# First-pair id broadcast moved to TensorE matmuls into idle PSUM banks, with evacuation copies reordered and the last pair's schedule rearranged

A Trainium2 kernel in raw Bass, reviewed for correctness before it was run.

## The reference

~~~python
import numpy as np
import jax
import jax.numpy as jnp
def _softmax(x, axis=-1):
    return jax.nn.softmax(x, axis=axis)
def _gelu(x):
    return jax.nn.gelu(x, approximate=True)
def _silu(x):
    return jax.nn.silu(x)
def _sigmoid(x):
    return jax.nn.sigmoid(x)
def _layernorm(x, axis=-1, eps=1e-05):
    m = jnp.mean(x, axis=axis, keepdims=True)
    v = jnp.var(x, axis=axis, keepdims=True)
    return (x - m) / jnp.sqrt(v + eps)
def _scatter_add(tgt, idx, src, axis=0):
    return tgt.at[idx].add(src)
def _segment_sum(src, seg, n):
    return jax.ops.segment_sum(src, seg, n)
kernel_name = 'mk_dlrm_tower_d1_rec_r8_f699b3'
def setup_inputs(seed: int=0):
    np.random.seed(seed)
    _w = jnp.asarray
    def _rec_inputs():
        import jax
        import jax.numpy as jnp
        _tk = jax.random.key(seed)
        dense_ctx = jax.random.normal(jax.random.fold_in(_tk, 190), (2048, 16), jnp.float32)
        ids = jnp.stack([jax.random.randint(jax.random.fold_in(_tk, 200 + f), (2048,), 0, v, jnp.int32) for f, v in enumerate([125000, 12500, 12500, 1000, 12500, 1000, 12500, 1000, 1000, 12500, 1250, 1000, 12500, 1000, 1000, 1000, 1250, 12500, 1250, 12500, 12500, 1250, 1000, 1000, 1000, 1000, 1000])], axis=1)
        tbl_0 = 0.05 * jax.random.normal(jax.random.fold_in(_tk, 500 + 0), (125000, 128), jnp.float32)
        tbl_1 = 0.05 * jax.random.normal(jax.random.fold_in(_tk, 500 + 1), (12500, 128), jnp.float32)
        tbl_2 = 0.05 * jax.random.normal(jax.random.fold_in(_tk, 500 + 2), (12500, 128), jnp.float32)
        tbl_3 = 0.05 * jax.random.normal(jax.random.fold_in(_tk, 500 + 3), (1000, 128), jnp.float32)
        tbl_4 = 0.05 * jax.random.normal(jax.random.fold_in(_tk, 500 + 4), (12500, 128), jnp.float32)
        tbl_5 = 0.05 * jax.random.normal(jax.random.fold_in(_tk, 500 + 5), (1000, 128), jnp.float32)
        tbl_6 = 0.05 * jax.random.normal(jax.random.fold_in(_tk, 500 + 6), (12500, 128), jnp.float32)
        tbl_7 = 0.05 * jax.random.normal(jax.random.fold_in(_tk, 500 + 7), (1000, 128), jnp.float32)
        tbl_8 = 0.05 * jax.random.normal(jax.random.fold_in(_tk, 500 + 8), (1000, 128), jnp.float32)
        tbl_9 = 0.05 * jax.random.normal(jax.random.fold_in(_tk, 500 + 9), (12500, 128), jnp.float32)
        tbl_10 = 0.05 * jax.random.normal(jax.random.fold_in(_tk, 500 + 10), (1250, 128), jnp.float32)
        tbl_11 = 0.05 * jax.random.normal(jax.random.fold_in(_tk, 500 + 11), (1000, 128), jnp.float32)
        tbl_12 = 0.05 * jax.random.normal(jax.random.fold_in(_tk, 500 + 12), (12500, 128), jnp.float32)
        tbl_13 = 0.05 * jax.random.normal(jax.random.fold_in(_tk, 500 + 13), (1000, 128), jnp.float32)
        tbl_14 = 0.05 * jax.random.normal(jax.random.fold_in(_tk, 500 + 14), (1000, 128), jnp.float32)
        tbl_15 = 0.05 * jax.random.normal(jax.random.fold_in(_tk, 500 + 15), (1000, 128), jnp.float32)
        tbl_16 = 0.05 * jax.random.normal(jax.random.fold_in(_tk, 500 + 16), (1250, 128), jnp.float32)
        tbl_17 = 0.05 * jax.random.normal(jax.random.fold_in(_tk, 500 + 17), (12500, 128), jnp.float32)
        tbl_18 = 0.05 * jax.random.normal(jax.random.fold_in(_tk, 500 + 18), (1250, 128), jnp.float32)
        tbl_19 = 0.05 * jax.random.normal(jax.random.fold_in(_tk, 500 + 19), (12500, 128), jnp.float32)
        tbl_20 = 0.05 * jax.random.normal(jax.random.fold_in(_tk, 500 + 20), (12500, 128), jnp.float32)
        tbl_21 = 0.05 * jax.random.normal(jax.random.fold_in(_tk, 500 + 21), (1250, 128), jnp.float32)
        tbl_22 = 0.05 * jax.random.normal(jax.random.fold_in(_tk, 500 + 22), (1000, 128), jnp.float32)
        tbl_23 = 0.05 * jax.random.normal(jax.random.fold_in(_tk, 500 + 23), (1000, 128), jnp.float32)
        tbl_24 = 0.05 * jax.random.normal(jax.random.fold_in(_tk, 500 + 24), (1000, 128), jnp.float32)
        tbl_25 = 0.05 * jax.random.normal(jax.random.fold_in(_tk, 500 + 25), (1000, 128), jnp.float32)
        tbl_26 = 0.05 * jax.random.normal(jax.random.fold_in(_tk, 500 + 26), (1000, 128), jnp.float32)
        _rk = jax.random.fold_in(_tk, 7)
        W_top1 = 0.0521996 * jax.random.normal(jax.random.fold_in(_tk, 801), (367, 512), jnp.float32)
        W_top2 = 0.0441942 * jax.random.normal(jax.random.fold_in(_tk, 802), (512, 256), jnp.float32)
        W_top3 = 0.0625 * jax.random.normal(jax.random.fold_in(_tk, 803), (256, 1), jnp.float32)
        b_top1 = jnp.zeros((512,), jnp.float32)
        b_top2 = jnp.zeros((256,), jnp.float32)
        return (dense_ctx, ids, tbl_0, tbl_1, tbl_2, tbl_3, tbl_4, tbl_5, tbl_6, tbl_7, tbl_8, tbl_9, tbl_10, tbl_11, tbl_12, tbl_13, tbl_14, tbl_15, tbl_16, tbl_17, tbl_18, tbl_19, tbl_20, tbl_21, tbl_22, tbl_23, tbl_24, tbl_25, tbl_26, W_top1, b_top1, W_top2, b_top2, W_top3)
    dense_ctx, ids, tbl_0, tbl_1, tbl_2, tbl_3, tbl_4, tbl_5, tbl_6, tbl_7, tbl_8, tbl_9, tbl_10, tbl_11, tbl_12, tbl_13, tbl_14, tbl_15, tbl_16, tbl_17, tbl_18, tbl_19, tbl_20, tbl_21, tbl_22, tbl_23, tbl_24, tbl_25, tbl_26, W_top1, b_top1, W_top2, b_top2, W_top3 = _rec_inputs()
    def _L0_rec_setup():
        import jax, jax.numpy as jnp
        import numpy as np
        NUM_FEATURES = 27
        EMBED_DIM = 128
        BATCH = 4096
        key = jax.random.key(seed)
        inputs = jax.random.normal(key, (BATCH, NUM_FEATURES, EMBED_DIM), dtype=jnp.float32)
        return {'inputs': inputs}
    _L0_rec_all = _L0_rec_setup()
    _L0_rec_in = {k: v for k, v in _L0_rec_all.items() if k in ()}
    del _L0_rec_all
    return {'dense_ctx': dense_ctx, 'ids': ids, 'tbl_0': tbl_0, 'tbl_1': tbl_1, 'tbl_2': tbl_2, 'tbl_3': tbl_3, 'tbl_4': tbl_4, 'tbl_5': tbl_5, 'tbl_6': tbl_6, 'tbl_7': tbl_7, 'tbl_8': tbl_8, 'tbl_9': tbl_9, 'tbl_10': tbl_10, 'tbl_11': tbl_11, 'tbl_12': tbl_12, 'tbl_13': tbl_13, 'tbl_14': tbl_14, 'tbl_15': tbl_15, 'tbl_16': tbl_16, 'tbl_17': tbl_17, 'tbl_18': tbl_18, 'tbl_19': tbl_19, 'tbl_20': tbl_20, 'tbl_21': tbl_21, 'tbl_22': tbl_22, 'tbl_23': tbl_23, 'tbl_24': tbl_24, 'tbl_25': tbl_25, 'tbl_26': tbl_26, 'W_top1': W_top1, 'b_top1': b_top1, 'W_top2': W_top2, 'b_top2': b_top2, 'W_top3': W_top3}
def reference(dense_ctx, ids, tbl_0, tbl_1, tbl_2, tbl_3, tbl_4, tbl_5, tbl_6, tbl_7, tbl_8, tbl_9, tbl_10, tbl_11, tbl_12, tbl_13, tbl_14, tbl_15, tbl_16, tbl_17, tbl_18, tbl_19, tbl_20, tbl_21, tbl_22, tbl_23, tbl_24, tbl_25, tbl_26, W_top1, b_top1, W_top2, b_top2, W_top3):
    import jax
    import jax.numpy as jnp
    def _L0_rec_ref(inputs):
        import jax, jax.numpy as jnp
        import numpy as np
        NUM_FEATURES = 27
        EMBED_DIM = 128
        BATCH = 4096
        interactions = jnp.einsum('bnd,bmd->bnm', inputs, inputs)
        n = inputs.shape[1]
        i, j = jnp.triu_indices(n, k=1)
        return interactions[:, i, j]
    e = jnp.stack([tbl_0[ids[:, 0]], tbl_1[ids[:, 1]], tbl_2[ids[:, 2]], tbl_3[ids[:, 3]], tbl_4[ids[:, 4]], tbl_5[ids[:, 5]], tbl_6[ids[:, 6]], tbl_7[ids[:, 7]], tbl_8[ids[:, 8]], tbl_9[ids[:, 9]], tbl_10[ids[:, 10]], tbl_11[ids[:, 11]], tbl_12[ids[:, 12]], tbl_13[ids[:, 13]], tbl_14[ids[:, 14]], tbl_15[ids[:, 15]], tbl_16[ids[:, 16]], tbl_17[ids[:, 17]], tbl_18[ids[:, 18]], tbl_19[ids[:, 19]], tbl_20[ids[:, 20]], tbl_21[ids[:, 21]], tbl_22[ids[:, 22]], tbl_23[ids[:, 23]], tbl_24[ids[:, 24]], tbl_25[ids[:, 25]], tbl_26[ids[:, 26]]], axis=1)
    z = _L0_rec_ref(e)
    z = z.reshape(z.shape[0], -1)
    h = jnp.concatenate([z, dense_ctx], axis=1)
    h = jnp.maximum(h @ W_top1 + b_top1, 0.0)
    h = jnp.maximum(h @ W_top2 + b_top2, 0.0)
    y = h @ W_top3
    return y
_drawn_inputs = setup_inputs
def setup_inputs(seed=0):
    import zlib
    import numpy as np
    out = dict(_drawn_inputs(seed))
    spreads = {'b_top1': (0.0, 0.1), 'b_top2': (0.0, 0.1)}
    factors = {}
    for name, (base, spread) in spreads.items():
        noise = np.random.default_rng([zlib.crc32(name.encode()), seed]).standard_normal(out[name].shape)
        drawn = base * np.exp(spread * noise) if base else spread * noise
        out[name] = jnp.asarray(drawn.astype(out[name].dtype))
    for name, factor in factors.items():
        out[name] = (out[name] * factor).astype(out[name].dtype)
    return out
~~~

## The kernel before

This version passed the check below.

~~~python
from contextlib import ExitStack
import numpy as np
import concourse.bass as bass
from concourse import mybir
F32 = mybir.dt.float32
F32R = mybir.dt.float32r
I32 = mybir.dt.int32
ALU = mybir.AluOpType
ACT = mybir.ActivationFunctionType
P = 128
BATCH = 2048
NF = 27
DIM = 128
DENSE = 16
HID1, HID2 = 512, 256
M1, M2 = HID1 // P, HID2 // P
TILES = 2
PAIR = TILES * P
PAIRS = BATCH // PAIR
VOCAB_ONEHOT = 1000
ROWS = 125
ROWS_PER = VOCAB_ONEHOT // ROWS
ONEHOT = [3, 5, 7, 8, 11, 13, 14, 15, 22, 23]
GATHERED = [f for f in range(NF) if f not in ONEHOT]
NG, NO = len(GATHERED), len(ONEHOT)
SLOT_FEATURE = GATHERED + ONEHOT
ONEHOT_RING = 3
IDS_HALVES = ((0, NO // 2), (NO // 2, NO))
EMB_BANKS = 3
LOOKUPS_A_BANK = 2
TURNS_A_BANK = 4
LOOKUP_BANKS = -(-NO // LOOKUPS_A_BANK)
TURN_BANKS = -(-NG // TURNS_A_BANK)
PAIR_BANKS = LOOKUP_BANKS + TILES * TURN_BANKS
FIRST_LOOKUP_BANKS = 3
HALVES, ABREAST = 2, 2
QUARTERS = HALVES * ABREAST
GROUPS = P // QUARTERS
GRAM_COLS = ABREAST * NF
HALF_ROWS = P // HALVES
GRAM_PART = HALF_ROWS + GRAM_COLS
GROUPS_A_BANK = 8
GRAM_BANKS = 2
TILE_GRAMS = GROUPS // GROUPS_A_BANK
PAIR_GRAMS = TILES * TILE_GRAMS
RUN = TILES * GROUPS
SHIFTS = 14
FIRSTS = NF - 1
STEP_FIRSTS = (9, 9, 8)
STEPS = len(STEP_FIRSTS)
DENSE_PART = 96
MLP_CHUNKS = M1 + M2 + 1
STAGES = 4
NQ = P
QUAD = 1
DENSE_COLUMN = (STEPS - 1) * P + DENSE_PART
def product_place(first, shift):
    step = min(first // STEP_FIRSTS[0], STEPS - 1)
    place = (shift - 1) * STEP_FIRSTS[step] + first - step * STEP_FIRSTS[0]
    if step == STEPS - 1 and place >= DENSE_PART:
        place += DENSE
    return step, place
def folded_pairs():
    seen, out = set(), []
    for first in range(FIRSTS):
        for shift in range(1, SHIFTS + 1):
            row, other = divmod(first * NF + first + shift, NF)
            pair = frozenset((row, other))
            if pair in seen:
                continue
            seen.add(pair)
            step, place = product_place(first, shift)
            slot = row if place >= row else row - NF
            out.append((step * P + place - slot, slot, other))
    assert len(out) == NF * (NF - 1) // 2
    return out
def build(nc, dense_t, ids_rows, ids_onehot, gathered_tables, onehot_tables, w1, w2, w3, b1, b2, out):
    with ExitStack() as ctx:
        def sb(name, shape, dt=F32):
            return ctx.enter_context(nc.sbuf_tensor(name, shape, dt))
        def sem(name):
            return ctx.enter_context(nc.semaphore(name))
        def bank(name):
            return ctx.enter_context(nc.psum_tensor(name, [P, 512], F32))
        idx = sb("idx", [P, PAIRS, TILES * NG], I32)
        ids_b = sb("ids_b", [P, NO, PAIR], I32)
        rows = sb("rows", [P, TILES, NG, DIM])
        emb = sb("emb", [P, TILES, P, NF])
        gram = sb("gram", [P, ABREAST, NF, RUN])
        z = sb("z", [P, STEPS, PAIR])
        table_hi = sb("table_hi", [P, NO, ROWS_PER, DIM], F32R)
        table_lo = sb("table_lo", [P, NO, ROWS_PER, DIM], F32R)
        onehot = sb("onehot", [P, ONEHOT_RING, ROWS_PER, PAIR], F32R)
        row_id_i = sb("row_id_i", [P, ROWS_PER], I32)
        ident = sb("ident", [P, P])
        w1_sb = sb("w1_sb", [P, STEPS, HID1])
        w2_sb = sb("w2_sb", [P, M1, HID2])
        w3_sb = sb("w3_sb", [P, M2])
        b1_sb = sb("b1_sb", [P, M1])
        b2_sb = sb("b2_sb", [P, M2])
        dense = sb("dense", [P, BATCH])
        h1 = sb("h1", [P, M1, PAIR])
        h2 = sb("h2", [P, M2, PAIR])
        y = sb("y", [1, 2, PAIR])
        products = nc.dram_tensor("products", (2, NF, NF, QUARTERS, RUN), F32)
        part = ROWS_PER * DIM
        gram_flat = gram[:, :, :, :].rearrange("p s j g -> p (s j g)")
        stages = [gram_flat[0:ROWS, k * part:(k + 1) * part] for k in range(STAGES - 1)]
        stages.append(h1[0:ROWS, :, :].rearrange("p m b -> p (m b)"))
        emb_ps = [bank(f"emb_ps{i}") for i in range(EMB_BANKS)]
        gram_ps = [bank(f"gram_ps{i}") for i in range(GRAM_BANKS)]
        mlp_ps = [bank(f"mlp_ps{i}") for i in range(2)]
        row_id = bank("row_id")
        idx_loaded = [sem(f"idx_loaded{i}") for i in range(2)]
        ids_first = [sem(f"ids_first{i}") for i in range(NO)]
        ids_loaded = [sem(f"ids_loaded{i}") for i in range(len(IDS_HALVES))]
        table_loaded = [sem(f"table_loaded{i}") for i in range(NO)]
        weights_loaded = sem("weights_loaded")
        dense_loaded = sem("dense_loaded")
        dense_placed = sem("dense_placed")
        gathered = [[sem(f"gathered{t}_{i}") for i in range(TURN_BANKS)] for t in range(TILES)]
        ident_steps = sem("ident_steps")
        table_rounded = sem("table_rounded")
        table_split = sem("table_split")
        cleared = sem("cleared")
        onehot_ready = sem("onehot_ready")
        looked_up = sem("looked_up")
        turned = sem("turned")
        emb_taken = sem("emb_taken")
        gram_full = sem("gram_full")
        gram_taken = sem("gram_taken")
        products_out = sem("products_out")
        z_loaded = sem("z_loaded")
        mlp_full = sem("mlp_full")
        mlp_taken = sem("mlp_taken")
        y_stored = [sem(f"y_stored{i}") for i in range(2)]
        Z_LOADS = STEPS + 1
        TABLE_PARTS = ((0, 120), (120, ROWS))
        def turn_bank(n):
            return n * TURNS_A_BANK, min(TURNS_A_BANK, NG - n * TURNS_A_BANK)
        def turns_before(p, t, n=0):
            return (p * TILES + t) * TURN_BANKS + n
        def lookups_by(p, n):
            return p * NO + min((n + 1) * LOOKUPS_A_BANK, NO)
        def emb_bank(p, n):
            return p * PAIR_BANKS + n
        def lookup_bank(p, n):
            return n + TURN_BANKS if p == 0 and n >= FIRST_LOOKUP_BANKS else n
        def tile_bank(p, t, n):
            return (FIRST_LOOKUP_BANKS if p == 0 and t == 0 else LOOKUP_BANKS + t * TURN_BANKS) + n
        def tile_end(t):
            return LOOKUP_BANKS + (t + 1) * TURN_BANKS
        block = ctx.enter_context(nc.Block())
        @block.sync
        def _(sp):
            def load_ids(p, half):
                k0, k1 = IDS_HALVES[half]
                sp.dma_start(ids_b[:, k0:k1, :],
                             ids_onehot[k0:k1, p * PAIR:(p + 1) * PAIR].partition_broadcast(P)
                             ).then_inc(ids_loaded[half], 16)
            def load_table(n):
                if n >= STAGES:
                    sp.wait_ge(table_split, n - STAGES + 1)
                table = onehot_tables[n].rearrange("(p j) d -> p (j d)", j=ROWS_PER)
                for p0, p1 in TABLE_PARTS:
                    sp.dma_start(stages[n % STAGES][p0:p1, :], table[p0:p1, :]).then_inc(table_loaded[n], 16)
            def store_products(p):
                sp.wait_ge(gram_taken, (p + 1) * PAIR_GRAMS)
                for q in range(QUARTERS):
                    half, s = divmod(q, ABREAST)
                    row = half * HALF_ROWS + s * NF
                    sp.dma_start(products[p % 2, :, :, q, :], gram[row:row + NF, s, :, :]).then_inc(products_out, 16)
            def entries(p, step, shift0, shift1):
                first = step * STEP_FIRSTS[0]
                offset = (p % 2) * NF * NF * PAIR + (first * (NF + 1) + shift0) * PAIR
                return bass.AP(products, offset, [[PAIR, shift1 - shift0], [(NF + 1) * PAIR, STEP_FIRSTS[step]],
                                                  [1, PAIR]])
            def load_z(p):
                if p > 0:
                    sp.wait_ge(mlp_full, (p - 1) * MLP_CHUNKS + M1)
                sp.wait_ge(products_out, (p + 1) * QUARTERS * 16)
                for step in range(STEPS - 1):
                    n = STEP_FIRSTS[step] * SHIFTS
                    sp.dma_start(z[0:n, step, :], entries(p, step, 1, SHIFTS + 1)).then_inc(z_loaded, 16)
                split = 1 + DENSE_PART // STEP_FIRSTS[-1]
                sp.dma_start(z[0:DENSE_PART, STEPS - 1, :], entries(p, STEPS - 1, 1, split)).then_inc(z_loaded, 16)
                sp.dma_start(z[DENSE_PART + DENSE:P, STEPS - 1, :],
                             entries(p, STEPS - 1, split, SHIFTS + 1)).then_inc(z_loaded, 16)
            def store_y(p):
                sp.wait_ge(mlp_taken, (p + 1) * MLP_CHUNKS)
                sp.dma_start(out[p * PAIR:(p + 1) * PAIR, :].rearrange("n o -> o n"), y[:, p % 2, :]
                             ).then_inc(y_stored[p % 2], 16)
            sp.dma_start(idx[:, 0, :], ids_rows[0, :, :]).then_inc(idx_loaded[0], 16)
            for n in range(NO):
                load_table(n)
                sp.dma_start(ids_b[:, n, :], ids_onehot[n, 0:PAIR].partition_broadcast(P)).then_inc(ids_first[n], 16)
            sp.dma_start(idx[:, 1:PAIRS, :], ids_rows[1:PAIRS, :, :].rearrange("a p f -> p a f")
                         ).then_inc(idx_loaded[1], 16)
            for dst, src in ((w1_sb, w1), (w2_sb, w2), (w3_sb, w3), (b1_sb, b1), (b2_sb, b2)):
                sp.dma_start(dst[:], src).then_inc(weights_loaded, 16)
            sp.dma_start(dense[DENSE_PART:DENSE_PART + DENSE, :], dense_t).then_inc(dense_loaded, 16)
            for p in range(PAIRS + 1):
                if p > 0:
                    store_products(p - 1)
                    load_z(p - 1)
                if p + 1 < PAIRS:
                    for half, (_, k1) in enumerate(IDS_HALVES):
                        sp.wait_ge(onehot_ready, p * NO + k1)
                        load_ids(p + 1, half)
                if p > 0:
                    store_y(p - 1)
            for par in range(2):
                sp.wait_ge(y_stored[par], 16 * (PAIRS // 2))
        @block.gpsimd
        def _(pool):
            nc.gpsimd.memset(ident[:], 0.0).then_inc(ident_steps, 1)
            nc.gpsimd.iota(row_id_i[:], pattern=[[1, ROWS_PER]], base=0,
                           channel_multiplier=ROWS_PER).then_inc(ident_steps, 1)
            pool.wait_ge(ident_steps, 2)
            nc.gpsimd.affine_select(out=ident[:], in_=ident[:], compare_op=ALU.not_equal, fill=1.0,
                                    base=0, pattern=[[-1, P]], channel_multiplier=1).then_inc(ident_steps, 1)
            for p in range(PAIRS):
                if p < 2:
                    pool.wait_ge(idx_loaded[p], 16)
                for t in range(TILES):
                    for n in range(TURN_BANKS):
                        if p > 0:
                            pool.wait_ge(turned, turns_before(p - 1, t, n + 1))
                        first, size = turn_bank(n)
                        for f in range(first, first + size):
                            col = t * NG + f
                            pool.indirect_dma_start(
                                out=rows[:, t, f, :], out_offset=None, in_=gathered_tables[f],
                                in_offset=bass.IndirectOffsetOnAxis(ap=idx[:, p, col:col + 1], axis=0),
                            ).then_inc(gathered[t][n], 16)
        @block.tensor
        def _(pe):
            def free_emb_bank(p, n):
                b = emb_bank(p, n)
                if b >= EMB_BANKS:
                    pe.wait_ge(emb_taken, b - EMB_BANKS + 1)
                return emb_ps[b % EMB_BANKS]
            def look_up(p, n):
                ps = free_emb_bank(p, lookup_bank(p, n))
                for k in range(n * LOOKUPS_A_BANK, min((n + 1) * LOOKUPS_A_BANK, NO)):
                    c0 = k % LOOKUPS_A_BANK * PAIR
                    if p == 0:
                        pe.wait_ge(table_split, k + 1)
                    pe.wait_ge(onehot_ready, p * NO + k + 1)
                    slot = (p * NO + k) % ONEHOT_RING
                    for j in range(ROWS_PER):
                        nc.tensor.matmul(ps[:, c0:c0 + PAIR], table_hi[0:ROWS, k, j, :], onehot[0:ROWS, slot, j, :],
                                         start=j == 0, stop=False)
                        last = nc.tensor.matmul(ps[:, c0:c0 + PAIR], table_lo[0:ROWS, k, j, :],
                                                onehot[0:ROWS, slot, j, :], start=False, stop=j == ROWS_PER - 1)
                    last.then_inc(looked_up, 1)
            def turn(p, t):
                for n in range(TURN_BANKS):
                    ps = free_emb_bank(p, tile_bank(p, t, n))
                    first, size = turn_bank(n)
                    pe.wait_ge(gathered[t][n], (p + 1) * 16 * size)
                    for f in range(size):
                        last = nc.tensor.transpose(ps[:, f * P:(f + 1) * P], rows[:, t, first + f, :], ident[:])
                    last.then_inc(turned, 1)
            def gram_products(p, t):
                pe.wait_ge(emb_taken, emb_bank(p, tile_end(t)))
                for i in range(TILE_GRAMS):
                    a = p * PAIR_GRAMS + t * TILE_GRAMS + i
                    if a >= GRAM_BANKS:
                        pe.wait_ge(gram_taken, a - GRAM_BANKS + 1)
                    ps = gram_ps[a % GRAM_BANKS]
                    for b in range(GROUPS_A_BANK):
                        group = i * GROUPS_A_BANK + b
                        for half in range(HALVES):
                            first = group * QUARTERS + half * ABREAST
                            samples = emb[:, t, first:first + ABREAST, :].rearrange("d s f -> d (s f)")
                            last = nc.tensor.matmul(
                                ps[half * HALF_ROWS:half * HALF_ROWS + GRAM_COLS, b * GRAM_COLS:(b + 1) * GRAM_COLS],
                                samples, samples, start=True, stop=True)
                    last.then_inc(gram_full, 1)
            def free_mlp_bank(chunk):
                if chunk >= 2:
                    pe.wait_ge(mlp_taken, chunk - 1)
                return mlp_ps[chunk % 2]
            def layer1(p):
                pe.wait_ge(dense_placed, p + 1)
                pe.wait_ge(z_loaded, (p + 1) * Z_LOADS * 16)
                for m in range(M1):
                    ps = free_mlp_bank(p * MLP_CHUNKS + m)
                    for s in range(STEPS):
                        k = P if s == STEPS - 1 else STEP_FIRSTS[s] * SHIFTS
                        last = nc.tensor.matmul(ps[:, 0:PAIR], w1_sb[0:k, s, m * P:(m + 1) * P], z[0:k, s, :],
                                                start=s == 0, stop=s == STEPS - 1)
                    last.then_inc(mlp_full, 1)
            def layer2(p):
                pe.wait_ge(mlp_taken, p * MLP_CHUNKS + M1)
                for m in range(M2):
                    ps = free_mlp_bank(p * MLP_CHUNKS + M1 + m)
                    for k in range(M1):
                        last = nc.tensor.matmul(ps[:, 0:PAIR], w2_sb[:, k, m * P:(m + 1) * P], h1[:, k, :],
                                                start=k == 0, stop=k == M1 - 1)
                    last.then_inc(mlp_full, 1)
            def layer3(p):
                pe.wait_ge(mlp_taken, p * MLP_CHUNKS + M1 + M2)
                ps = free_mlp_bank(p * MLP_CHUNKS + M1 + M2)
                for k in range(M2):
                    last = nc.tensor.matmul(ps[0:1, 0:PAIR], w3_sb[:, k:k + 1], h2[:, k, :],
                                            start=k == 0, stop=k == M2 - 1)
                last.then_inc(mlp_full, 1)
            pe.wait_ge(ident_steps, 3)
            pe.wait_ge(cleared, 1)
            for p in range(PAIRS + 1):
                if p < PAIRS:
                    for n in range(LOOKUP_BANKS):
                        if p == 0 and n == FIRST_LOOKUP_BANKS:
                            turn(p, 0)
                        look_up(p, n)
                    if p > 0:
                        turn(p, 0)
                if p > 0:
                    if p == 1:
                        pe.wait_ge(weights_loaded, 5 * 16)
                    layer1(p - 1)
                if p < PAIRS:
                    turn(p, 1)
                if p > 0:
                    layer2(p - 1)
                if p < PAIRS:
                    gram_products(p, 0)
                if p > 0:
                    layer3(p - 1)
                if p < PAIRS:
                    gram_products(p, 1)
        @block.vector
        def _(dve):
            def make_onehot(p, k):
                seq = p * NO + k
                half = 0 if k < IDS_HALVES[0][1] else 1
                if p == 0:
                    dve.wait_ge(ids_first[k], 16)
                else:
                    dve.wait_ge(ids_loaded[half], p * 16)
                if seq >= ONEHOT_RING:
                    dve.wait_ge(looked_up, seq - ONEHOT_RING + 1)
                nc.vector.tensor_tensor(
                    onehot[0:ROWS, seq % ONEHOT_RING, :, :],
                    ids_b[0:ROWS, k, :].unsqueeze(1).broadcast_to([ROWS, ROWS_PER, PAIR]),
                    row_id[0:ROWS, 0:ROWS_PER].unsqueeze(2).broadcast_to([ROWS, ROWS_PER, PAIR]),
                    ALU.is_equal).then_inc(onehot_ready, 1)
            for i in range(GRAM_BANKS):
                last = nc.vector.memset(gram_ps[i][:, :], 0.0)
            last.then_inc(cleared, 1)
            dve.wait_ge(ident_steps, 2)
            nc.vector.tensor_copy(row_id[:, 0:ROWS_PER], row_id_i[:]).then_inc(cleared, 1)
            dve.wait_ge(cleared, 2)
            for n in range(NO):
                dve.wait_ge(table_loaded[n], 16 * len(TABLE_PARTS))
                dve.wait_ge(table_rounded, n + 1)
                nc.vector.tensor_tensor(table_lo[0:ROWS, n, :, :].rearrange("p j d -> p (j d)"), stages[n % STAGES],
                                        table_hi[0:ROWS, n, :, :].rearrange("p j d -> p (j d)").bitcast(F32),
                                        ALU.subtract).then_inc(table_split, 1)
                make_onehot(0, n)
            for p in range(1, PAIRS):
                for k in range(NO):
                    make_onehot(p, k)
        @block.scalar
        def _(act):
            def round_table(n):
                act.wait_ge(table_loaded[n], 16 * len(TABLE_PARTS))
                nc.scalar.copy(table_hi[0:ROWS, n, :, :].rearrange("p j d -> p (j d)"), stages[n % STAGES]
                               ).then_inc(table_rounded, 1)
            def take_lookups(p, n):
                act.wait_ge(looked_up, lookups_by(p, n))
                k0 = n * LOOKUPS_A_BANK
                size = min(LOOKUPS_A_BANK, NO - k0)
                slot = NG + k0
                nc.scalar.copy(emb[:, :, :, slot:slot + size].rearrange("d t b f -> d f (t b)"),
                               emb_ps[emb_bank(p, lookup_bank(p, n)) % EMB_BANKS][:, 0:size * PAIR].rearrange("d (f b) -> d f b", f=size)
                               ).then_inc(emb_taken, 1)
            def take_turned(p, t):
                for n in range(TURN_BANKS):
                    act.wait_ge(turned, turns_before(p, t, n + 1))
                    first, size = turn_bank(n)
                    ps = emb_ps[emb_bank(p, tile_bank(p, t, n)) % EMB_BANKS]
                    nc.scalar.copy(emb[:, t, :, first:first + size].rearrange("d b f -> d f b"),
                                   ps[:, 0:size * P].rearrange("d (f b) -> d f b", f=size)).then_inc(emb_taken, 1)
            def take_gram(p, t):
                if t == 0 and p > 0:
                    act.wait_ge(products_out, p * QUARTERS * 16)
                for i in range(TILE_GRAMS):
                    a = p * PAIR_GRAMS + t * TILE_GRAMS + i
                    act.wait_ge(gram_full, a + 1)
                    g0 = t * GROUPS + i * GROUPS_A_BANK
                    nc.scalar.copy(
                        gram[0:GRAM_PART, :, :, g0:g0 + GROUPS_A_BANK].rearrange("r s j g -> r g (s j)"),
                        gram_ps[a % GRAM_BANKS][0:GRAM_PART, 0:GROUPS_A_BANK * GRAM_COLS].rearrange(
                            "r (g c) -> r g c", c=GRAM_COLS)).then_inc(gram_taken, 1)
            def take_layer1(p):
                for m in range(M1):
                    chunk = p * MLP_CHUNKS + m
                    act.wait_ge(mlp_full, chunk + 1)
                    nc.scalar.activation(h1[:, m, :], mlp_ps[chunk % 2][:, 0:PAIR], ACT.Relu,
                                         bias=b1_sb[:, m:m + 1]).then_inc(mlp_taken, 1)
            def take_layer2(p):
                for m in range(M2):
                    chunk = p * MLP_CHUNKS + M1 + m
                    act.wait_ge(mlp_full, chunk + 1)
                    nc.scalar.activation(h2[:, m, :], mlp_ps[chunk % 2][:, 0:PAIR], ACT.Relu,
                                         bias=b2_sb[:, m:m + 1]).then_inc(mlp_taken, 1)
            def take_layer3(p):
                chunk = p * MLP_CHUNKS + M1 + M2
                act.wait_ge(mlp_full, chunk + 1)
                if p >= 2:
                    act.wait_ge(y_stored[p % 2], p // 2 * 16)
                nc.scalar.copy(y[:, p % 2, :].rearrange("o (g q) -> o q g", q=QUARTERS),
                               mlp_ps[chunk % 2][0:1, 0:PAIR].rearrange("o (q g) -> o q g", q=QUARTERS)
                               ).then_inc(mlp_taken, 1)
            def place_dense(p):
                if p == 0:
                    act.wait_ge(dense_loaded, 16)
                nc.scalar.copy(z[DENSE_PART:DENSE_PART + DENSE, STEPS - 1, :].rearrange("d (q g) -> d q g", q=QUARTERS),
                               dense[DENSE_PART:DENSE_PART + DENSE, p * PAIR:(p + 1) * PAIR].rearrange(
                                   "d (g q) -> d q g", q=QUARTERS)).then_inc(dense_placed, 1)
            ahead = EMB_BANKS * LOOKUPS_A_BANK
            for n in range(ahead):
                round_table(n)
            for p in range(PAIRS + 1):
                if p < PAIRS:
                    for n in range(LOOKUP_BANKS):
                        if p == 0 and n == FIRST_LOOKUP_BANKS:
                            take_turned(p, 0)
                        take_lookups(p, n)
                        if p == 0:
                            for k in range(ahead + n * LOOKUPS_A_BANK, min(ahead + (n + 1) * LOOKUPS_A_BANK, NO)):
                                round_table(k)
                    if p > 0:
                        take_turned(p, 0)
                if p > 0:
                    take_layer1(p - 1)
                if p < PAIRS:
                    place_dense(p)
                    take_turned(p, 1)
                if p > 0:
                    take_layer2(p - 1)
                if p < PAIRS:
                    if p == 0:
                        act.wait_ge(table_split, NO)
                    take_gram(p, 0)
                if p > 0:
                    take_layer3(p - 1)
                if p < PAIRS:
                    take_gram(p, 1)
def layer1_layout(w):
    laid = np.zeros((STEPS, P, HID1), w.dtype)
    for c, row, other in folded_pairs():
        i, j = sorted((SLOT_FEATURE[row], SLOT_FEATURE[other]))
        n = i * NF - i * (i + 1) // 2 + (j - i - 1)
        laid[c // NQ, (c % NQ) * QUAD + row] = w[n]
    q = DENSE_COLUMN % NQ
    laid[DENSE_COLUMN // NQ, q * QUAD:q * QUAD + DENSE] = w[NF * (NF - 1) // 2:]
    return laid.transpose(1, 0, 2)
def kernel(**inputs):
    import concourse.bacc as bacc
    from concourse.bass_utils import run_bass_kernel_spmd
    a = {k: np.asarray(v) for k, v in inputs.items()}
    ids = a["ids"]
    nc = bacc.Bacc("TRN2", target_bir_lowering=False, num_devices=1)
    arrays = {}
    def dram(name, array):
        arrays[name] = np.ascontiguousarray(array)
        return nc.dram_tensor(name, arrays[name].shape, mybir.dt.from_np(arrays[name].dtype),
                              kind="ExternalInput").ap()
    out = nc.dram_tensor("out", (BATCH, 1), F32, kind="ExternalOutput").ap()
    build(
        nc,
        dram("dense_t", a["dense_ctx"].T),
        dram("ids_rows", ids[:, GATHERED].reshape(PAIRS, TILES, P, NG).transpose(0, 2, 1, 3)
             .reshape(PAIRS, P, TILES * NG)),
        dram("ids_onehot", ids[:, ONEHOT].T),
        [dram(f"tbl_{f}_rows", a[f"tbl_{f}"]) for f in GATHERED],
        [dram(f"tbl_{f}_rows", a[f"tbl_{f}"]) for f in ONEHOT],
        dram("w1", layer1_layout(a["W_top1"])),
        dram("w2", a["W_top2"].reshape(M1, P, HID2).transpose(1, 0, 2)),
        dram("w3", a["W_top3"].reshape(M2, P).T),
        dram("b1", a["b_top1"].reshape(M1, P).T),
        dram("b2", a["b_top2"].reshape(M2, P).T),
        out,
    )
    r = run_bass_kernel_spmd(nc, [arrays], core_ids=[0])
    return r.results[0]["out"]
~~~

## The change

The first pair's ten one-hot id rows are loaded by one small DMA instead of ten partition-broadcast DMAs. VectorE converts them to fp32, and TensorE spreads each row over 125 partitions with a selector matmul into the still idle gram and MLP banks, from which VectorE builds the one-hots. ScalarE's evacuation copies now walk their destinations along the contiguous direction. The last pair's transposes and gram products run before the previous pair's MLP, so that its products are ready sooner.

~~~diff
--- before.py
+++ after.py
@@ -106,14 +106,19 @@
         part = ROWS_PER * DIM
         gram_flat = gram[:, :, :, :].rearrange("p s j g -> p (s j g)")
         stages = [gram_flat[0:ROWS, k * part:(k + 1) * part] for k in range(STAGES - 1)]
         stages.append(h1[0:ROWS, :, :].rearrange("p m b -> p (m b)"))
+        first_ids_i = z[0:NO, 0, :].bitcast(I32)
+        first_ids = z[0:NO, 1, :]
         emb_ps = [bank(f"emb_ps{i}") for i in range(EMB_BANKS)]
         gram_ps = [bank(f"gram_ps{i}") for i in range(GRAM_BANKS)]
         mlp_ps = [bank(f"mlp_ps{i}") for i in range(2)]
         row_id = bank("row_id")
+        spread_ps = [ps[:, c0:c0 + PAIR] for ps in (*gram_ps, *mlp_ps) for c0 in (0, PAIR)]
         idx_loaded = [sem(f"idx_loaded{i}") for i in range(2)]
-        ids_first = [sem(f"ids_first{i}") for i in range(NO)]
+        ids_first = sem("ids_first")
+        ids_first_f = sem("ids_first_f")
+        ids_spread = sem("ids_spread")
         ids_loaded = [sem(f"ids_loaded{i}") for i in range(len(IDS_HALVES))]
         table_loaded = [sem(f"table_loaded{i}") for i in range(NO)]
         weights_loaded = sem("weights_loaded")
         dense_loaded = sem("dense_loaded")
@@ -190,11 +195,11 @@
                 sp.wait_ge(mlp_taken, (p + 1) * MLP_CHUNKS)
                 sp.dma_start(out[p * PAIR:(p + 1) * PAIR, :].rearrange("n o -> o n"), y[:, p % 2, :]
                              ).then_inc(y_stored[p % 2], 16)
             sp.dma_start(idx[:, 0, :], ids_rows[0, :, :]).then_inc(idx_loaded[0], 16)
+            sp.dma_start(first_ids_i, ids_onehot[:, 0:PAIR]).then_inc(ids_first, 16)
             for n in range(NO):
                 load_table(n)
-                sp.dma_start(ids_b[:, n, :], ids_onehot[n, 0:PAIR].partition_broadcast(P)).then_inc(ids_first[n], 16)
             sp.dma_start(idx[:, 1:PAIRS, :], ids_rows[1:PAIRS, :, :].rearrange("a p f -> p a f")
                          ).then_inc(idx_loaded[1], 16)
             for dst, src in ((w1_sb, w1), (w2_sb, w2), (w3_sb, w3), (b1_sb, b1), (b2_sb, b2)):
                 sp.dma_start(dst[:], src).then_inc(weights_loaded, 16)
@@ -306,61 +311,79 @@
                 for k in range(M2):
                     last = nc.tensor.matmul(ps[0:1, 0:PAIR], w3_sb[:, k:k + 1], h2[:, k, :],
                                             start=k == 0, stop=k == M2 - 1)
                 last.then_inc(mlp_full, 1)
+            def spread_ids(k):
+                nc.tensor.matmul(spread_ps[k % len(spread_ps)][0:ROWS, :],
+                                 ident[0:NO, k:k + 1].broadcast_to([NO, ROWS]), first_ids,
+                                 start=True, stop=True).then_inc(ids_spread, 1)
             pe.wait_ge(ident_steps, 3)
             pe.wait_ge(cleared, 1)
+            pe.wait_ge(ids_first_f, 1)
+            for k in range(len(spread_ps)):
+                spread_ids(k)
             for p in range(PAIRS + 1):
                 if p < PAIRS:
                     for n in range(LOOKUP_BANKS):
                         if p == 0 and n == FIRST_LOOKUP_BANKS:
                             turn(p, 0)
                         look_up(p, n)
+                        if p == 0 and n == 0:
+                            for k in range(len(spread_ps), NO):
+                                spread_ids(k)
                     if p > 0:
                         turn(p, 0)
+                if p == PAIRS - 1:
+                    turn(p, 1)
+                    gram_products(p, 0)
+                    gram_products(p, 1)
                 if p > 0:
                     if p == 1:
                         pe.wait_ge(weights_loaded, 5 * 16)
                     layer1(p - 1)
-                if p < PAIRS:
+                if p < PAIRS - 1:
                     turn(p, 1)
                 if p > 0:
                     layer2(p - 1)
-                if p < PAIRS:
+                if p < PAIRS - 1:
                     gram_products(p, 0)
                 if p > 0:
                     layer3(p - 1)
-                if p < PAIRS:
+                if p < PAIRS - 1:
                     gram_products(p, 1)
         @block.vector
         def _(dve):
             def make_onehot(p, k):
                 seq = p * NO + k
                 half = 0 if k < IDS_HALVES[0][1] else 1
                 if p == 0:
-                    dve.wait_ge(ids_first[k], 16)
+                    dve.wait_ge(ids_spread, k + 1)
+                    ids = spread_ps[k % len(spread_ps)][0:ROWS, :]
                 else:
                     dve.wait_ge(ids_loaded[half], p * 16)
+                    ids = ids_b[0:ROWS, k, :]
                 if seq >= ONEHOT_RING:
                     dve.wait_ge(looked_up, seq - ONEHOT_RING + 1)
                 nc.vector.tensor_tensor(
                     onehot[0:ROWS, seq % ONEHOT_RING, :, :],
-                    ids_b[0:ROWS, k, :].unsqueeze(1).broadcast_to([ROWS, ROWS_PER, PAIR]),
+                    ids.unsqueeze(1).broadcast_to([ROWS, ROWS_PER, PAIR]),
                     row_id[0:ROWS, 0:ROWS_PER].unsqueeze(2).broadcast_to([ROWS, ROWS_PER, PAIR]),
                     ALU.is_equal).then_inc(onehot_ready, 1)
             for i in range(GRAM_BANKS):
                 last = nc.vector.memset(gram_ps[i][:, :], 0.0)
             last.then_inc(cleared, 1)
+            dve.wait_ge(ids_first, 16)
+            nc.vector.tensor_copy(first_ids, first_ids_i).then_inc(ids_first_f, 1)
             dve.wait_ge(ident_steps, 2)
             nc.vector.tensor_copy(row_id[:, 0:ROWS_PER], row_id_i[:]).then_inc(cleared, 1)
             dve.wait_ge(cleared, 2)
             for n in range(NO):
+                make_onehot(0, n)
                 dve.wait_ge(table_loaded[n], 16 * len(TABLE_PARTS))
                 dve.wait_ge(table_rounded, n + 1)
                 nc.vector.tensor_tensor(table_lo[0:ROWS, n, :, :].rearrange("p j d -> p (j d)"), stages[n % STAGES],
                                         table_hi[0:ROWS, n, :, :].rearrange("p j d -> p (j d)").bitcast(F32),
                                         ALU.subtract).then_inc(table_split, 1)
-                make_onehot(0, n)
             for p in range(1, PAIRS):
                 for k in range(NO):
                     make_onehot(p, k)
         @block.scalar
@@ -373,29 +396,29 @@
                 act.wait_ge(looked_up, lookups_by(p, n))
                 k0 = n * LOOKUPS_A_BANK
                 size = min(LOOKUPS_A_BANK, NO - k0)
                 slot = NG + k0
-                nc.scalar.copy(emb[:, :, :, slot:slot + size].rearrange("d t b f -> d f (t b)"),
-                               emb_ps[emb_bank(p, lookup_bank(p, n)) % EMB_BANKS][:, 0:size * PAIR].rearrange("d (f b) -> d f b", f=size)
+                nc.scalar.copy(emb[:, :, :, slot:slot + size].rearrange("d t b f -> d (t b) f"),
+                               emb_ps[emb_bank(p, lookup_bank(p, n)) % EMB_BANKS][:, 0:size * PAIR].rearrange("d (f b) -> d b f", f=size)
                                ).then_inc(emb_taken, 1)
             def take_turned(p, t):
                 for n in range(TURN_BANKS):
                     act.wait_ge(turned, turns_before(p, t, n + 1))
                     first, size = turn_bank(n)
                     ps = emb_ps[emb_bank(p, tile_bank(p, t, n)) % EMB_BANKS]
-                    nc.scalar.copy(emb[:, t, :, first:first + size].rearrange("d b f -> d f b"),
-                                   ps[:, 0:size * P].rearrange("d (f b) -> d f b", f=size)).then_inc(emb_taken, 1)
+                    nc.scalar.copy(emb[:, t, :, first:first + size],
+                                   ps[:, 0:size * P].rearrange("d (f b) -> d b f", f=size)).then_inc(emb_taken, 1)
             def take_gram(p, t):
                 if t == 0 and p > 0:
                     act.wait_ge(products_out, p * QUARTERS * 16)
                 for i in range(TILE_GRAMS):
                     a = p * PAIR_GRAMS + t * TILE_GRAMS + i
                     act.wait_ge(gram_full, a + 1)
                     g0 = t * GROUPS + i * GROUPS_A_BANK
                     nc.scalar.copy(
-                        gram[0:GRAM_PART, :, :, g0:g0 + GROUPS_A_BANK].rearrange("r s j g -> r g (s j)"),
+                        gram[0:GRAM_PART, :, :, g0:g0 + GROUPS_A_BANK].rearrange("r s j g -> r (s j) g"),
                         gram_ps[a % GRAM_BANKS][0:GRAM_PART, 0:GROUPS_A_BANK * GRAM_COLS].rearrange(
-                            "r (g c) -> r g c", c=GRAM_COLS)).then_inc(gram_taken, 1)
+                            "r (g c) -> r c g", c=GRAM_COLS)).then_inc(gram_taken, 1)
             def take_layer1(p):
                 for m in range(M1):
                     chunk = p * MLP_CHUNKS + m
                     act.wait_ge(mlp_full, chunk + 1)
@@ -434,22 +457,27 @@
                             for k in range(ahead + n * LOOKUPS_A_BANK, min(ahead + (n + 1) * LOOKUPS_A_BANK, NO)):
                                 round_table(k)
                     if p > 0:
                         take_turned(p, 0)
+                if p == PAIRS - 1:
+                    take_turned(p, 1)
+                    take_gram(p, 0)
+                    take_gram(p, 1)
                 if p > 0:
                     take_layer1(p - 1)
                 if p < PAIRS:
                     place_dense(p)
+                if p < PAIRS - 1:
                     take_turned(p, 1)
                 if p > 0:
                     take_layer2(p - 1)
-                if p < PAIRS:
-                    if p == 0:
-                        act.wait_ge(table_split, NO)
+                if p == 0:
+                    act.wait_ge(table_split, NO)
+                if p < PAIRS - 1:
                     take_gram(p, 0)
                 if p > 0:
                     take_layer3(p - 1)
-                if p < PAIRS:
+                if p < PAIRS - 1:
                     take_gram(p, 1)
 def layer1_layout(w):
     laid = np.zeros((STEPS, P, HID1), w.dtype)
     for c, row, other in folded_pairs():
~~~

## The check

The check is the build for the chip, then a run in the instruction-level simulator with its race detector on. The run must end, and the outputs must be finite and agree with the reference within bounds. The ways it can end:

A. it passes
B. a data race: two accesses to the same memory (SBUF, PSUM or DRAM) that nothing orders, a PSUM bank conflict among them
C. a semaphore race: a wait that different increments can meet, or an increment or clear that is not ordered with a wait and can change what the wait sees
D. deadlock or hang: instructions wait on each other for ever, whether the build finds the cycle, the simulator stops, or the run times out
E. NaN or inf turns up in an output or on the way
F. wrong values: finite, but they differ from the reference by more than the check allows
G. a read of memory that was never written or still holds another tile's data, or an access out of bounds
H. the build refuses the kernel: no space, an operand or instruction that the hardware rules do not allow, or a check of the builder such as low-precision accumulation
I. the chip stops the program with an error

## The review, before the run

**Operands of the first-pair compare (least trusted).** `row_id = bank("row_id")` is a PSUM tensor. For pairs 1 to 7 the compare still takes `ids = ids_b[0:ROWS, k, :]` from SBUF, so one input is in PSUM. For pair 0 the new line is `ids = spread_ps[k % len(spread_ps)][0:ROWS, :]`, also PSUM. All ten `make_onehot(0, k)` calls therefore issue a `tensor_tensor` whose two tensor inputs both lie in PSUM. Neither is a pointer scalar; both are broadcast access patterns.

The Trainium skill, "PSUM — Partial Sum Buffer", allows a VectorE instruction at most one tensor input from PSUM; given two, the chip reads the second as zeros. A builder that enforces this stops here, before any simulation. If it is only modelled, `row_id` reads as 0 and pair 0's one-hots are wrong.

**PSUM banks of the spread.** `spread_ps` puts k=0 and k=1 in the two halves of `gram_ps[0]`, and k=2 and k=3 in `gram_ps[1]`. PE issues eight `spread_ids` with no wait between them. `make_onehot(0, 0)` waits only for `ids_spread >= 1`, then reads 8×256 elements per partition from `gram_ps[0]`. Meanwhile `spread_ids(1)` may write columns 256:512 of the same bank and quadrants.

The same page calls this a collision even at disjoint columns. k=2 against `spread_ids(3)` is equally unordered. From k=3 on, the wait `looked_up >= seq - 2` places DVE after all eight spreads. This is an independent second fault, met only at run time.

**Reuse of the spread banks.** `spread_ids(8)` and `(9)` follow `look_up(0, 0)`, which waited for `onehot_ready` 1 and 2, so the old readers of `gram_ps[0]` are done. `make_onehot(0, 8)` needs `looked_up >= 6`, which comes after spread 9. `gram_products(0, 0)` and `layer1(0)` follow `look_up(0, 4)`, which needs `onehot_ready >= 10`. Safe.

**Memset and unused gram rows.** PE waits `cleared >= 1` before spreading. Gram rows 54 to 63 now hold finite ids instead of zeros, and `store_products` never stores them. Safe.

**z as staging.** The DMA writes `z[0:10, 0]`, DVE waits `ids_first` 16 and writes `z[0:10, 1]`, and PE waits `ids_first_f`. `load_z(0)` comes after `gram_taken` and `products_out`, hence after every spread. `place_dense` writes step 2 only. Safe.

**VectorE order swap.** `make_onehot(0, n)` now precedes split n. It needs lookup n-3, hence split n-3, which is earlier. Loads 6 to 9 need splits 2 to 5, whose one-hots need at most lookup 2. One-hot 9 needs lookup 6, after `turn(0, 0)`, which ScalarE serves once it has rounded table 9. No cycle.

**Last pair.** PE and ScalarE are reordered alike: turn 0, turn 1, gram 0, gram 1, then layers 1 to 3 of pair 6. `take_gram(7, 0)` waits `products_out >= 448`, which `store_products(6)` supplies before `store_y(6)` blocks SP. `place_dense(7)` still follows `take_layer1(6)`. No hang, and bank counts are unchanged.

**Copies.** Lookups are [256, size] on both sides, turned tiles [128, size], gram [54, 8]. `(t b)` and `(s j)` merge with a uniform stride. The same elements move.

**Semaphores and numerics.** `ids_first` gets one DMA of 16. `ids_spread` has one in-order producer and ten increments. Ids below 1000 are exact in fp32, and the selector column sums one nonzero term. The stationary [10, 125] with step 0 looks legal.

Chances: A 9%, B 31%, C 1%, D 1%, E 1%, F 6%, G 1%, H 49%, I 1%.

Forecast: H

## The result

The version was refused by the build.

~~~text
AssertionError: tensor_tensor: in0 and in1 cannot both be in PSUM; an instruction reads at most one non-scalar input from PSUM (copy one to SBUF first)
  line 502, in kernel: build(
  line 353, in build: @block.vector
  line 380, in _: make_onehot(0, n)
  line 366, in make_onehot: nc.vector.tensor_tensor(
~~~

## The repair

A later version passed the same check. Against the failing version:

~~~diff
--- before.py
+++ after.py
@@ -356,18 +356,20 @@
                 seq = p * NO + k
                 half = 0 if k < IDS_HALVES[0][1] else 1
                 if p == 0:
-                    dve.wait_ge(ids_spread, k + 1)
-                    ids = spread_ps[k % len(spread_ps)][0:ROWS, :]
+                    dve.wait_ge(ids_spread, k // 2 * 2 + 2)
+                    ids, row = spread_ps[k % len(spread_ps)][0:ROWS, :], row_id_i
                 else:
                     dve.wait_ge(ids_loaded[half], p * 16)
-                    ids = ids_b[0:ROWS, k, :]
+                    ids, row = ids_b[0:ROWS, k, :], row_id
                 if seq >= ONEHOT_RING:
                     dve.wait_ge(looked_up, seq - ONEHOT_RING + 1)
+                operands = [ids.unsqueeze(1).broadcast_to([ROWS, ROWS_PER, PAIR]),
+                            row[0:ROWS, 0:ROWS_PER].unsqueeze(2).broadcast_to([ROWS, ROWS_PER, PAIR])]
+                if p == 0:
+                    operands.reverse()
                 nc.vector.tensor_tensor(
                     onehot[0:ROWS, seq % ONEHOT_RING, :, :],
-                    ids.unsqueeze(1).broadcast_to([ROWS, ROWS_PER, PAIR]),
-                    row_id[0:ROWS, 0:ROWS_PER].unsqueeze(2).broadcast_to([ROWS, ROWS_PER, PAIR]),
-                    ALU.is_equal).then_inc(onehot_ready, 1)
+                    *operands, ALU.is_equal).then_inc(onehot_ready, 1)
             for i in range(GRAM_BANKS):
                 last = nc.vector.memset(gram_ps[i][:, :], 0.0)
             last.then_inc(cleared, 1)
~~~

## Why

**The fault.** The one-hot compare is a `tensor_tensor` with two tensor inputs. The second is `row_id[0:ROWS, 0:ROWS_PER]`, and `row_id = bank("row_id")` allocates it with `nc.psum_tensor`. Before the change the first input was `ids_b[0:ROWS, k, :]`, and `ids_b` comes from `sb(...)`. That was one input in SBUF and one in PSUM, and that version passed.

The change moves the first pair's ids into PSUM. `spread_ps` is built from slices of `gram_ps` and `mlp_ps`, and the new branch sets `ids = spread_ps[k % len(spread_ps)][0:ROWS, :]` when `p == 0`. The other operand stays `row_id`. So every `make_onehot(0, k)` has both inputs in PSUM, and neither is a scalar operand. Pairs 1 to 7 keep `ids_b` and remain legal.

**How the message arises.** The traceback goes from `@block.vector` through `make_onehot(0, n)` to `nc.vector.tensor_tensor(`. Calls with `p == 0` come only from the loop `for n in range(NO)`, and all ten have the same operand placement. The first of them, n = 0, is therefore the one refused. The assertion, "in0 and in1 cannot both be in PSUM", looks only at where the operands live. No timing or value plays a part, and nothing was simulated.

**What the repair does.** The line `ids, row = spread_ps[k % len(spread_ps)][0:ROWS, :], row_id_i` removes the fault. `row_id_i` is the int32 iota in SBUF, the same numbers from which `row_id` is copied. The first pair then has one PSUM input, the ids, and one SBUF input, the row numbers. The other branch, `ids, row = ids_b[0:ROWS, k, :], row_id`, keeps the old arrangement.

`row_id_i` is safe to read there: `dve.wait_ge(ident_steps, 2)` stands before the loop and covers the iota. The compare stays exact, because ids and row numbers are below 1000. This is a cure, since the instruction no longer has two PSUM inputs.

`operands.reverse()` exchanges the inputs for the first pair, so in0 is again an int32 SBUF tensor and in1 an fp32 PSUM tensor, as in the version that passed. `is_equal` is symmetric, so the result is the same. The assertion quoted does not depend on order, so the exchange is not what answers it. Whether it was needed for another reason is not shown.

`dve.wait_ge(ids_spread, k // 2 * 2 + 2)` has nothing to do with the build error. Slices k and k + 1, for even k, are the two halves of one bank. The old wait, `k + 1`, let the read of k = 0 run while the matmul for k = 1 might still write the same bank. The new wait is 2 for k = 0 and 1, 4 for k = 2 and 3, and 10 for k = 8 and 9. It can always be met: matmuls 8 and 9 follow `look_up(0, 0)`, which needs the one-hots and the table splits of k = 0 and 1, all of them issued on VectorE before the one-hots of k = 8 and 9.

**What stays open.** The failing version never ran, so no run shows whether the old wait would have been reported as a race. The repaired version passed with both changes together; no run of a version with only the operand change is shown. The rest of the change, including the reversed copies and the last pair's schedule, stands unaltered in the version that passed.

## On a chip

Yes: the Trainium skill, "PSUM — Partial Sum Buffer", says that a VectorE instruction given two tensor inputs from PSUM reads the second as zeros and reports no error. Here the second is `row_id`, so the first pair's ids would be compared with 0 and the lookups of nonzero ids would give zero embeddings, finite and, as far as this fault goes, silently wrong for the first 256 samples. This rests on that page and the code; no chip run is shown.

## The review in hindsight

The review named the cause and chose the right letter. The deciding step was to look up the declaration of the operand that the diff does not touch: "`row_id = bank("row_id")` is a PSUM tensor." With that set beside the new `ids = spread_ps[k % len(spread_ps)][0:ROWS, :]`, it followed that all ten `make_onehot(0, k)` calls have two PSUM tensor inputs, and that neither is a pointer scalar.

It also ordered the two suspicions correctly. The bank sharing between `make_onehot(0, 0)` and `spread_ids(1)` was called "an independent second fault, met only at run time", so a refusal at build would come first. The repair widens exactly that wait, which agrees with the suspicion, though no run shows the race itself.

The parts it marked safe, such as the order swap on VectorE, the reuse of the spread banks and the last pair's order, are unchanged in the version that passed, apart from the wider wait on `ids_spread`. No real flaw is visible.

## What to carry to other kernels

When a change moves one operand of a two-input VectorE instruction into PSUM, look up where the other operand is allocated, even if its line is not in the diff. A name such as `row_id` does not tell its memory; the allocation does. At most one tensor input may come from PSUM, and the cure is to take the other from SBUF, where a copy may already exist. When two results share a bank, also check by bank, not by column, that the reader waits for every write to it, or that the write waits for the reader.
